# Modulated transformer block: cumulative attention mixer and packed-weight feed-forward

A Trainium2 kernel in raw Bass, and a series of changes to it. Each change is traced through the code, then its result is given.

The kernel runs two phases, `mixer` and then `ffn`, over a sequence cut into NB blocks of T = 512 columns, with D held as DT = 4 groups of 128 partitions. In each phase the sync, tensor, scalar, gpsimd and vector engines run their own instruction streams: a prologue, a `Fori` loop over blocks, and a tail, with work for later blocks interleaved into the steps `j` of the current one. Activations are split into high and low fp16 parts for the matmuls, and results collect in eight PSUM banks that several uses share. Single SBUF buffers such as `X`, `N` and `RS` are reused from block to block. Within a phase, order between engines comes from counting semaphores, whose wait values are mostly computed from the block index and the step.

## The inputs

The reference program's inputs, by name, type and shape:

~~~text
L0_attn_x: float32 [1, 4096, 512]
L0_attn_w_qkv: float32 [1536, 512]
L0_attn_w_swiglu: float32 [4096, 512]
L0_attn_w_out: float32 [512, 2048]
L0_ffn_gate_up_packed: int32 [2816, 64]
L0_ffn_gate_up_scales: float16 [4, 2816]
L0_ffn_down_packed: int32 [512, 176]
L0_ffn_down_scales: float16 [11, 512]
L0_c: float32 [1, 512]
L0_wmod: float32 [512, 3072]
~~~

## The kernel

This version passes the check below. Parts that the changes do not touch are left out, as marked.

~~~python
from contextlib import ExitStack
import concourse.bass as bass
from concourse import mybir
ALU = mybir.AluOpType
ACT = mybir.ActivationFunctionType
F32 = mybir.dt.float32
F16 = mybir.dt.float16
BF16 = mybir.dt.bfloat16
I32 = mybir.dt.int32
P = 128
def program(nc, xT, wqkvT, wswT, woutT, packed, gu_scales, down_scales, c_col, wmod, outT):
    D, S = xT.shape
    T = 512
    NB = S // T
    DT = D // P
    FT = woutT.shape[0] // P
    I_T = gu_scales.shape[1] // 2
    GU = DT * 2 * I_T * P
    QKV = 3 * DT
    LN_EPS, RMS_EPS, CUM_EPS, FFN_EPS = 1e-5, 1.1920929e-07, 1e-6, 1e-6
    xT_t = xT.rearrange("(c p) s -> p c s", p=P)
    outT_t = outT.rearrange("(c p) s -> p c s", p=P)
    h_dram = nc.dram_tensor("h_scratch", [D, S], F32, kind="Internal").ap()
    x1_dram = nc.dram_tensor("x1_scratch", [D, S], F32, kind="Internal").ap()
# ... lines 25 to 27 left out
    with whole:
        def sem(name):
            return whole.enter_context(nc.semaphore(name))
        def keep(name, shape, dt):
            return whole.enter_context(nc.sbuf_tensor(name, shape, dt))
# ... lines 33 to 35 left out
        bank = [whole.enter_context(nc.psum_tensor(f"bank{i}", [P, T], F32)) for i in range(8)]
        SA, CA, GA, SB, CB, GB = (slice(DT * i, DT * i + DT) for i in range(6))
        mixer(nc, locals())
        ffn(nc, locals())
def counts(eng, *values):
    return [n if isinstance(n, int) else eng.snap(n) for n in values]
def mixer(nc, v):
    P_, T, NB, DT, FT, QKV, S = P, v["T"], v["NB"], v["DT"], v["FT"], v["QKV"], v["S"]
    mod, ones, eps, bank = v["mod"], v["ones"], v["eps"], v["bank"]
    SA, CA, GA = v["SA"], v["CA"], v["GA"]
    GB = v["GB"]
    xT_t, h_t, x1_t = v["xT_t"], v["h_t"], v["x1_t"]
    with ExitStack() as ctx:
        def sb(name, shape, dt):
            return ctx.enter_context(nc.sbuf_tensor(name, shape, dt))
        def sem(name):
            return v["sem"]("a_" + name)
# ... lines 53 to 55 left out
        X = sb("X", [P, DT, T], F32)
        H = sb("H", [P, 2, DT, T], F16)
        K = sb("K", [P, DT, T], F32)
        V = sb("V", [P, DT, T], F32)
        Q = sb("Q", [P, DT, T], F32)
        Y = sb("Y", [P, 2, DT, T], F16)
        SQ = sb("SQ", [P, 2, T], F32)
        RS = sb("RS", [P, T], F32)
        RD = sb("RD", [P, 2, T], F32)
        G = sb("G", [P, T], F32)
        UG = sb("UG", [P, 2, 2, T], F16)
        XR = sb("XR", [P, T], F32)
        HR = sb("HR", [P, T], F32)
# ... lines 69 to 72 left out
        U_BANK, G_BANK, R_BANK, O_BANK = bank[0], bank[1], bank[2:4], bank[4:8]
        MEAN, VAR, HSQ, KSQ, QSQ = range(5)
        SLOT = [0, 1, 0, 1, 0]
        WAVE = {VAR: 0, HSQ: 1, KSQ: 2, QSQ: 3}
# ... lines 77 to 130 left out
        x1_stored = sem("x1_stored")
        def tok(b):
            return bass.ds(b * T, T)
        wq_src = v["wqkvT"].rearrange("(c p) n -> p c n", p=P)
        ws_src = v["wswT"].rearrange("(c p) n -> p c n", p=P)
        wo_src = v["woutT"].rearrange("(c p) n -> p c n", p=P)
        pieces = [(wqkv[:, :, :, n * T:(n + 1) * T], wq_src[:, :, n * T:(n + 1) * T]) for n in range(QKV * P // T)]
        pieces += [(wsw[:, :, :, n * T:(n + 1) * T], ws_src[:, :, n * T:(n + 1) * T]) for n in range(2 * FT * P // T)]
        pieces += [(wout[:, :, n * DT:(n + 1) * DT, :], wo_src[:, n * DT:(n + 1) * DT, :]) for n in range(FT // DT)]
        wmod_t = v["wmod"].rearrange("(k p) n -> p k n", p=P)
        wmod_sb = wsw[:, 1, :, :].rearrange("p c n -> p (c n)").bitcast(F32)
        HALF = 3 * DT * P
        assert DT * HALF <= DT * FT * P
        block = ctx.enter_context(nc.Block())
        @block.sync
        def _(sp):
            def load_x(b):
                if not (isinstance(b, int) and b == 0):
                    sp.wait_ge(H_low, DT * b)
                sp.dma_start(X[:], xT_t[:, :, tok(b)]).then_inc(x_loaded, 16)
            def store_h(b):
                sp.wait_ge(h_ready, DT * (b + 1))
                sp.dma_start(h_t[:, :, tok(b)], X[:]).then_inc(h_stored, 16)
            def residual(b):
                stored, = counts(sp, 16 * (b + 1))
                sp.wait_ge(h_stored, stored)
                for c in range(DT):
                    free, ready = counts(sp, 16 * (DT * b + c), DT * b + c + 1)
                    sp.wait_ge(x1_stored, free)
                    sp.dma_start(XR[:], xT_t[:, c, tok(b)]).then_inc(res_loaded, 16)
                    sp.dma_start(HR[:], h_t[:, c, tok(b)]).then_inc(res_loaded, 16)
                    sp.wait_ge(x1_ready, ready)
                    sp.dma_start(x1_t[:, c, tok(b)], XR[:]).then_inc(x1_stored, 16)
            sp.dma_start(cc[:, 0, :], v["c_col"]).then_inc(c_loaded, 16)
            load_x(0)
            for half in range(2):
                if half:
                    sp.wait_ge(mod_summed, 1)
                for k in range(DT):
                    sp.dma_start(wmod_sb[:, k * HALF:(k + 1) * HALF],
                                 wmod_t[:, k, half * HALF:(half + 1) * HALF]).then_inc(wmod_loaded, 16)
            for n, (_, src) in enumerate(pieces):
                if n == QKV * P // T + 2:
                    store_h(0)
                if n >= 2:
                    sp.wait_ge(w_low, n - 1)
                sp.dma_start(stage[n % 2][:], src).then_inc(w_loaded[n % 2], 16)
            load_x(1)
            store_h(1)
            def iteration(b, s1):
                if s1:
                    load_x(b + 2)
                    store_h(b + 2)
                residual(b)
            with sp.Fori(0, NB - 2) as b:
                iteration(b, True)
            iteration(NB - 2, False)
            iteration(NB - 1, False)
            sp.wait_ge(h_stored, 16 * NB)
            sp.wait_ge(x1_stored, 16 * DT * NB)
        @block.tensor
        def _(pe):
            def reduce(kind, b):
                slot = SLOT[kind]
                if kind == MEAN:
                    pe.wait_ge(tile_sum, 3 * (b + 1))
                else:
                    pe.wait_ge(sq_sum, 3 * (4 * b + WAVE[kind] + 1))
                if kind in (HSQ,):
                    pe.wait_ge(centred, DT * (b + 1))
                elif kind == QSQ:
                    pe.wait_ge(root, 4 * b + 2)
                elif kind == KSQ:
                    pe.wait_ge(root, 4 * b + 1)
                elif not (isinstance(b, int) and b == 0):
                    pe.wait_ge(root, 4 * b)
                nc.tensor.matmul(R_BANK[slot][:], ones[:], RS[:], start=True, stop=True).then_inc(reduced, 1)
            def three_pass(out, w, x, kt, last_kt, first=0):
                for k in range(kt):
# ... lines 210 to 213 left out
            def qkv(b, order=((1, 0), (0, 1), (2, 2))):
                pe.wait_ge(H_high, DT * (b + 1))
                pe.wait_ge(H_low, DT * (b + 1))
                n = 0
                for part, _ in order:
                    for c in range(DT):
                        out = bank[n % 2]
                        col = (part * DT + c) * P
                        if n >= 2:
                            pe.wait_ge(qkv_out, QKV * b + n - 1)
                        elif not (isinstance(b, int) and b == 0):
                            pe.wait_ge((ug_ready, g_silu)[n], FT * (b - 1))
                            pe.wait_ge(qkv_out, QKV * b)
                        three_pass(out[:], lambda pw, k: wqkv[:, pw, k, col:col + P],
                                   lambda px, k: H[:, px, k, :], DT, 0).then_inc(qkv_done, 1)
# ... lines 229 to 242 left out
            def swiglu(b, s2, s1):
                pe.wait_ge(Y_high, DT * (b + 1))
                pe.wait_ge(Y_low, DT * (b + 1))
                for j in range(FT):
                    for which, out, done, read in ((0, U_BANK, u_done, ug_ready), (1, G_BANK, g_done, g_silu)):
                        if j == 0:
                            pe.wait_ge(read, FT * b)
                            pe.wait_ge(qkv_out, QKV * (b + 2 if s2 else b + 1))
                        else:
                            pe.wait_ge(read, FT * b + j)
# ... lines 253 to 260 left out
            def iteration(b, s2, s1):
                if s2:
                    qkv(b + 1)
                swiglu(b, s2, s1)
# ... lines 265 to 270 left out
                        mm = nc.tensor.matmul(bank[4 + half][:, n:n + 1], wmod_sb[:, k * HALF + n * P:k * HALF + (n + 1) * P],
                                              cc[:, 1, k:k + 1], start=(k == 0), stop=(k == DT - 1))
                mm.then_inc(mod_summed, 1)
            for kind in (MEAN, VAR, HSQ):
                reduce(kind, 0)
            pe.wait_ge(w_low, QKV * P // T)
            pe.wait_ge(w_high, QKV * P // T)
            qkv(0)
            for kind in (MEAN, VAR, HSQ):
                reduce(kind, 1)
            pe.wait_ge(w_low, len(pieces))
            pe.wait_ge(w_high, len(pieces))
            with pe.Fori(0, NB - 2) as b:
                iteration(b, True, True)
            iteration(NB - 2, True, False)
            iteration(NB - 1, False, False)
        @block.scalar
        def _(act):
            def square(kind, b, src, ready, per, c0=0):
                use = 4 * b + WAVE[kind]
                for c in range(DT):
                    act.wait_ge(ready, per * b + c0 + c + 1)
                    if c >= 2:
                        act.wait_ge(sq_sum, 3 * use + 1)
                    elif not (isinstance(b, int) and b == 0 and kind == VAR):
                        act.wait_ge(sq_sum, 3 * use - 1 + c)
                    nc.scalar.activation(SQ[:, c % 2, :], src[:, c, :], ACT.Square).then_inc(squared, 1)
            def sqrt(kind, b):
                slot = SLOT[kind]
                use = 4 * b + WAVE[kind]
                act.wait_ge(reduced, 5 * b + kind + 1)
                if kind == VAR:
                    if not (isinstance(b, int) and b == 0):
                        act.wait_ge(k_norm, DT * b)
                elif kind == HSQ:
                    if not (isinstance(b, int) and b == 0):
                        act.wait_ge(q_norm, DT * b)
                elif kind == KSQ:
                    act.wait_ge(scaled, DT * (b + 1))
                else:
                    act.wait_ge(hn_ready, DT * (b + 1))
                nc.scalar.activation(RD[:, slot, :], R_BANK[slot][:], ACT.Sqrt,
                                     bias=eps[:, (0 if kind == VAR else 1):(1 if kind == VAR else 2)]).then_inc(root, 1)
            def s1_var(b):
                square(VAR, b, X, centred, DT)
            def s1_h(b):
                square(HSQ, b, X, h_ready, DT)
            def s1_split(b):
                for c in range(DT):
                    act.wait_ge(hn_ready, DT * b + c + 1)
                    if c == 0 and not (isinstance(b, int) and b == 0):
                        act.wait_ge(qkv_done, QKV * b)
                    nc.scalar.activation(H[:, 0, c, :], X[:, c, :], ACT.Copy).then_inc(H_high, 1)
            def copy_out(b, n, dst):
                act.wait_ge(qkv_done, QKV * b + n + 1)
                nc.scalar.activation(dst[:, n % DT, :], bank[n % 2][:], ACT.Copy).then_inc(qkv_out, 1)
            def s2_copies(b):
# ... lines 328 to 343 left out
            def s2_exp(b):
                for c in range(DT):
                    act.wait_ge(k_norm, DT * b + c + 1)
                    nc.scalar.activation(K[:, c, :], K[:, c, :], ACT.Exp).then_inc(k_exp, 1)
            def s2_sigmoid(b):
                for c in range(DT):
                    act.wait_ge(q_norm, DT * b + c + 1)
                    nc.scalar.activation(Q[:, c, :], Q[:, c, :], ACT.Sigmoid).then_inc(q_sig, 1)
# ... lines 352 to 367 left out
            def iteration(b, s2, s1):
                if s2:
                    s2_copies(b + 1)
                for j in range(FT):
                    hidden(b, j)
                    if s2 and j == 1:
                        sqrt(KSQ, b + 1)
                        sqrt(QSQ, b + 1)
                    if s2 and j == 2:
                        s2_exp(b + 1)
                    if s2 and j == 3:
                        s2_sigmoid(b + 1)
                    if s1 and j == 8:
                        s1_var(b + 2)
                    if s1 and j == 9:
                        sqrt(VAR, b + 2)
                    if s1 and j == 11:
                        s1_h(b + 2)
                    if s1 and j == 12:
                        sqrt(HSQ, b + 2)
                    if s1 and j == 14:
                        s1_split(b + 2)
                if s2:
                    s2_split(b + 1)
            def split(n):
                act.wait_ge(w_loaded[n % 2], 16 * (n // 2 + 1))
                if n == QKV * P // T:
                    act.wait_ge(mod_summed, 2)
                nc.scalar.activation(pieces[n][0][:, 0], stage[n % 2][:], ACT.Copy).then_inc(w_high, 1)
            act.wait_ge(c_loaded, 16)
            nc.scalar.activation(cc[:, 1, :], cc[:, 0, :], ACT.Silu).then_inc(c_silu, 1)
            for n in range(QKV * P // T):
                split(n)
            act.wait_ge(const_ready, 1)
# ... lines 402 to 405 left out
            s1_split(0)
            for n in range(QKV * P // T, len(pieces)):
                split(n)
            s2_copies(0)
            sqrt(KSQ, 0)
            sqrt(QSQ, 0)
            s2_exp(0)
            s2_sigmoid(0)
            s2_split(0)
            s1_var(1)
            sqrt(VAR, 1)
            s1_h(1)
            sqrt(HSQ, 1)
            s1_split(1)
            with act.Fori(0, NB - 2) as b:
                iteration(b, True, True)
            iteration(NB - 2, True, False)
            iteration(NB - 1, False, False)
        @block.gpsimd
        def _(pool):
            def add_squares(kind, b):
                use = 4 * b + WAVE[kind]
                pool.wait_ge(reduced, 5 * b + kind)
                pool.wait_ge(squared, DT * use + 2)
                nc.gpsimd.tensor_tensor(RS[:], SQ[:, 0, :], SQ[:, 1, :], ALU.add).then_inc(sq_sum, 1)
                for c in range(2, DT):
                    pool.wait_ge(squared, DT * use + c + 1)
                    pool.wait_ge(sq_sum, 3 * use + c - 1)
                    nc.gpsimd.tensor_tensor(RS[:], RS[:], SQ[:, c % 2, :], ALU.add).then_inc(sq_sum, 1)
            def add_x(b):
                pool.wait_ge(x_loaded, 16 * (b + 1))
                if not (isinstance(b, int) and b == 0):
                    pool.wait_ge(reduced, 5 * b)
                nc.gpsimd.tensor_tensor(RS[:], X[:, 0, :], X[:, 1, :], ALU.add).then_inc(tile_sum, 1)
                for c in range(2, DT):
                    pool.wait_ge(tile_sum, 3 * b + c - 1)
                    nc.gpsimd.tensor_tensor(RS[:], RS[:], X[:, c, :], ALU.add).then_inc(tile_sum, 1)
            def weigh(b):
                for c in range(DT):
                    pool.wait_ge(k_exp, DT * b + c + 1)
                    pool.wait_ge(qkv_out, QKV * (b + 1))
                    nc.gpsimd.tensor_tensor(V[:, c, :], K[:, c, :], V[:, c, :], ALU.mult).then_inc(wv_ready, 1)
            def low(b, j):
                pool.wait_ge(UG_high, FT * b + j + 1)
                nc.gpsimd.tensor_tensor(UG[:, j % 2, 1, :], G[:], UG[:, j % 2, 0, :], ALU.subtract).then_inc(UG_low, 1)
            def iteration(b, s2, s1):
                if s2:
                    add_squares(KSQ, b + 1)
                    add_squares(QSQ, b + 1)
                for j in range(FT):
                    low(b, j)
                    if s2 and j == 2:
                        weigh(b + 1)
                    if s1 and j == 6:
                        add_x(b + 2)
                    if s1 and j == 8:
                        add_squares(VAR, b + 2)
                    if s1 and j == 11:
                        add_squares(HSQ, b + 2)
            add_x(0)
            add_squares(VAR, 0)
            add_squares(HSQ, 0)
            add_squares(KSQ, 0)
            add_squares(QSQ, 0)
            weigh(0)
            add_x(1)
            add_squares(VAR, 1)
            add_squares(HSQ, 1)
            with pool.Fori(0, NB - 2) as b:
                iteration(b, True, True)
            iteration(NB - 2, True, False)
            iteration(NB - 1, False, False)
        @block.vector
        def _(dve):
            def inverse(kind, b):
                n = 4 * b + WAVE[kind] + 1
                dve.wait_ge(root, n)
                nc.vector.reciprocal(RD[:, SLOT[kind], :], RD[:, SLOT[kind], :]).then_inc(recip, 1)
                dve.wait_ge(recip, n)
            def times(dst, a, b_, done):
                nc.vector.tensor_tensor(dst, a, b_, ALU.mult).then_inc(done, 1)
            def s1_centre(b):
                dve.wait_ge(reduced, 5 * b + MEAN + 1)
                for c in range(DT):
                    nc.vector.tensor_tensor(X[:, c, :], X[:, c, :], R_BANK[SLOT[MEAN]][:], ALU.subtract).then_inc(centred, 1)
            def s1_modulate(b):
                inverse(VAR, b)
                for c in range(DT):
                    dve.wait_ge(squared, DT * (4 * b + WAVE[VAR] + 1))
                    times(X[:, c, :], X[:, c, :], RD[:, SLOT[VAR], :], scaled)
                for c in range(DT):
                    dve.wait_ge(scaled, DT * b + c + 1)
                    nc.vector.tensor_scalar(X[:, c, :], X[:, c, :], mod[:, CA][:, c:c + 1], mod[:, SA][:, c:c + 1],
                                            ALU.mult, ALU.add).then_inc(h_ready, 1)
            def s1_norm(b):
                inverse(HSQ, b)
                dve.wait_ge(h_stored, 16 * (b + 1))
                dve.wait_ge(squared, DT * (4 * b + WAVE[HSQ] + 1))
                for c in range(DT):
                    times(X[:, c, :], X[:, c, :], RD[:, SLOT[HSQ], :], hn_ready)
            def s1_low(b):
                for c in range(DT):
                    dve.wait_ge(H_high, DT * b + c + 1)
                    nc.vector.tensor_tensor(H[:, 1, c, :], X[:, c, :], H[:, 0, c, :], ALU.subtract).then_inc(H_low, 1)
            def s2_norm(b):
                inverse(KSQ, b)
# ... lines 512 to 546 left out
            def s2_low(b):
                for c in range(DT):
                    dve.wait_ge(Y_high, DT * b + c + 1)
                    nc.vector.tensor_tensor(Y[:, 1, c, :], V[:, c, :], Y[:, 0, c, :], ALU.subtract).then_inc(Y_low, 1)
# ... lines 551 to 554 left out
            def residual(b):
                dve.wait_ge(out_used, FT * (b + 1))
                for c in range(DT):
                    n = DT * b + c
                    dve.wait_ge(res_loaded, 32 * (n + 1))
                    nc.vector.tensor_tensor(HR[:], HR[:], O_BANK[c][:], ALU.add).then_inc(res_sum, 1)
                    dve.wait_ge(res_sum, n + 1)
                    nc.vector.scalar_tensor_tensor(XR[:], HR[:], mod[:, GA][:, c:c + 1], XR[:],
                                                   ALU.mult, ALU.add).then_inc(x1_ready, 1)
            def iteration(b, s2, s1):
                for j in range(FT):
                    hidden(b, j)
                    if s2 and j == 1:
                        s2_norm(b + 1)
                    if s2 and j == 3:
                        scan(b + 1, K, 0, k_exp, k_run, k_carry)
                    if s2 and j == 4:
                        scan(b + 1, V, 1, wv_ready, v_run, v_carry)
                    if s2 and j == 5:
                        s2_inverse(b + 1)
                    if s2 and j == 6:
                        s2_mean(b + 1)
                        s2_gate(b + 1)
                    if s1 and j == 7:
                        s1_centre(b + 2)
                    if s1 and j == 10:
                        s1_modulate(b + 2)
                    if s1 and j == 13:
                        s1_norm(b + 2)
                    if s1 and j == 15:
                        s1_low(b + 2)
                if s2:
                    s2_low(b + 1)
                residual(b)
# ... lines 589 to 598 left out
            nc.vector.memset(gtmp[:], 0.0).then_inc(const_ready, 1)
            for n in range(QKV * P // T):
                split(n)
            for half in range(2):
# ... lines 603 to 620 left out
            s1_low(0)
            for n in range(QKV * P // T, len(pieces)):
                split(n)
            s2_norm(0)
            scan(0, K, 0, k_exp, k_run, k_carry)
            scan(0, V, 1, wv_ready, v_run, v_carry)
            s2_inverse(0)
            s2_mean(0)
            s2_gate(0)
            s2_low(0)
            s1_centre(1)
            s1_modulate(1)
            s1_norm(1)
            s1_low(1)
            with dve.Fori(0, NB - 2) as b:
                iteration(b, True, True)
            iteration(NB - 2, True, False)
            iteration(NB - 1, False, False)
def ffn(nc, v):
    T, NB, DT, I_T, GU, D = v["T"], v["NB"], v["DT"], v["I_T"], v["GU"], v["D"]
    mod, ones, eps, bank = v["mod"], v["ones"], v["eps"], v["bank"]
    SB, CB, GB = v["SB"], v["CB"], v["GB"]
    x1_t, outT_t = v["x1_t"], v["outT_t"]
    NSUM = DT - 1
    with ExitStack() as ctx:
        def sb(name, shape, dt):
            return ctx.enter_context(nc.sbuf_tensor("f_" + name, shape, dt))
        def sem(name):
            return v["sem"]("f_" + name)
        DOWN = I_T * D
        CH = DOWN // 4
        NC = (GU + DOWN) // CH
        assert CH * NC == GU + DOWN and GU % CH == 0 and DOWN % CH == 0
        word = sb("word", [P, 2, CH], I32)
        low3 = sb("low3", [P, CH], I32)
# ... lines 656 to 666 left out
        N = sb("N", [P, DT, T], F32)
        H = sb("H", [P, 2, 2, DT, T], F16)
        SQ = sb("SQ", [P, 2, T], F32)
        SQY = sb("SQY", [P, 2, T], F32)
        RS = sb("RS", [P, T], F32)
        RSY = sb("RSY", [P, T], F32)
        RV = sb("RV", [P, T], F32)
        RY = sb("RY", [P, T], F32)
        A = sb("A", [P, 3, 4, T], F32)
        HH = sb("HH", [P, 3, 2, T], F16)
        Y = sb("Y", [P, DT, T], F32)
        X = sb("X", [P, DT, T], F32)
        EV = bank[0:3]
        R = bank[3]
        O = bank[4:8]
        def slot(j):
            return 2 if j == I_T - 1 else j % 2
        GROUPS = 2 * DT
        EV_BANK = [m % 3 for m in range(GROUPS)]
        def before(m):
            if m >= 3:
                return 0, m - 3
            return 1, max(k for k in range(GROUPS) if EV_BANK[k] == EV_BANK[m])
        lane_ready, shift_ready, words_loaded, decode = map(sem, ("lane_ready", "shift_ready", "words_loaded", "decode"))
        wordsem = [words_loaded, sem("words_loaded1")]
        words_used, decoded = sem("words_used"), sem("decoded")
        scales_loaded, scales_ready = sem("scales_loaded"), sem("scales_ready")
        n_loaded, x_sum, mean_red, centred = map(sem, ("n_loaded", "x_sum", "mean_red", "centred"))
        squared, sq_sum, var_red, var_root, var_recip = map(sem, ("squared", "sq_sum", "var_red", "var_root", "var_recip"))
        scaled, h_ready, H_high, H_low = map(sem, ("scaled", "h_ready", "H_high", "H_low"))
        group_done, by_act, by_dve = map(sem, ("group_done", "by_act", "by_dve"))
        halves, gate_silu, hid_ready = map(sem, ("halves", "gate_silu", "hid_ready"))
        HH_high, HH_low, down_used, y_copied = map(sem, ("HH_high", "HH_low", "down_used", "y_copied"))
        y_squared, y_sum, y_red, y_root, y_recip = map(sem, ("y_squared", "y_sum", "y_red", "y_root", "y_recip"))
        y_norm, res_loaded, out_ready, out_stored = map(sem, ("y_norm", "res_loaded", "out_ready", "out_stored"))
        block = ctx.enter_context(nc.Block())
        def tok(b):
            return bass.ds(b * T, T)
        def first(b):
            return isinstance(b, int) and b == 0
        def blocks(eng, iteration):
            iteration(0, 0, False, True)
            with eng.Fori(1, NB - 2, 2) as b:
                iteration(b, 1, True, True)
                iteration(b + 1, 0, True, True)
            iteration(NB - 1, 1, True, False)
        def slot_free(eng, done, b, j):
            if j < 2:
                if not first(b):
                    eng.wait_ge(done, I_T * b - 2 + j)
            elif j == I_T - 1:
                if not first(b):
                    eng.wait_ge(done, I_T * b)
            else:
                eng.wait_ge(done, I_T * b + j - 1)
        @block.sync
        def _(sp):
            sp.dma_start(gu_16[:], v["gu_scales"]).then_inc(scales_loaded, 16)
            sp.dma_start(down_row[:], v["down_scales"].to_broadcast([P, DOWN])).then_inc(scales_loaded, 16)
            sp.dma_start(N[:], x1_t[:, :, tok(0)]).then_inc(n_loaded, 16)
            for n in range(NC):
                if n >= 2:
                    sp.wait_ge(words_used, n - 1)
                for r in range(P // 8):
                    sp.dma_start(word[8 * r:8 * r + 8, n % 2, :],
                                 v["packed"][r:r + 1, n * CH:(n + 1) * CH].to_broadcast([8, CH])).then_inc(wordsem[n % 2], 16)
            def iteration(b, s, prev, nxt):
                if nxt:
                    sp.wait_ge(H_low, DT * (b + 1))
                    sp.dma_start(N[:], x1_t[:, :, tok(b + 1)]).then_inc(n_loaded, 16)
                if prev:
                    output(b - 1)
            def output(b):
                if not first(b):
                    sp.wait_ge(out_stored, 16 * b)
                sp.dma_start(X[:], x1_t[:, :, tok(b)]).then_inc(res_loaded, 16)
                sp.wait_ge(out_ready, DT * (b + 1))
                sp.dma_start(outT_t[:, :, tok(b)], X[:]).then_inc(out_stored, 16)
            blocks(sp, iteration)
            output(NB - 1)
            sp.wait_ge(out_stored, 16 * NB)
        @block.tensor
        def _(pe):
            def bank_free(means, variances, ys):
                for s, n in ((centred, means * DT), (var_root, variances), (y_root, ys)):
                    if not (isinstance(n, int) and n <= 0):
                        pe.wait_ge(s, n)
            def mean(b):
                pe.wait_ge(x_sum, NSUM * (b + 1))
                nc.tensor.matmul(R[:], ones[:], RS[:], start=True, stop=True).then_inc(mean_red, 1)
            def variance(b):
                pe.wait_ge(sq_sum, NSUM * (b + 1))
                nc.tensor.matmul(R[:], ones[:], RS[:], start=True, stop=True).then_inc(var_red, 1)
            def y_square(b):
                pe.wait_ge(y_sum, NSUM * (b + 1))
                nc.tensor.matmul(R[:], ones[:], RSY[:], start=True, stop=True).then_inc(y_red, 1)
            def down(b, j):
                pe.wait_ge(HH_high, I_T * b + j + 1)
                pe.wait_ge(HH_low, I_T * b + j + 1)
                if j == 0 and not first(b):
                    pe.wait_ge(y_copied, DT * b)
                for c in range(DT):
                    col = j * D + c * P
                    for w, part in ((down_hi, 0), (down_lo, 0), (down_hi, 1)):
                        mm = nc.tensor.matmul(O[c][:], w[:, col:col + P], HH[:, slot(j), part, :],
                                              start=(j == 0 and w is down_hi and part == 0),
                                              stop=(j == I_T - 1 and part == 1))
                mm.then_inc(down_used, 1)
            def iteration(b, s, prev, nxt):
                pe.wait_ge(H_high, DT * (b + 1))
                pe.wait_ge(H_low, DT * (b + 1))
                for j in range(I_T):
                    if nxt and j == 5:
                        bank_free(b + 2, b + 1, b)
                        variance(b + 1)
                    for m in range(GROUPS):
                        back, k = before(m)
                        if not (j == 0 and back and first(b)):
                            pe.wait_ge((by_act, by_dve)[k % 2], DT * (I_T * b + j - back) + k // 2 + 1)
                        which, g = m // DT, m % DT
                        col = (g * 2 * I_T + which * I_T + j) * P
                        for part in range(2):
                            mm = nc.tensor.matmul(EV[EV_BANK[m]][:], values[:, col:col + P], H[:, s, part, g, :],
                                                  start=part == 0, stop=part == 1)
                        mm.then_inc(group_done, 1)
                    if j >= 2:
                        down(b, j - 2)
                    elif prev:
                        down(b - 1, I_T - 2 + j)
                    if nxt and j == 1:
                        bank_free(b + 1, b + 1, b - 1)
                        mean(b + 1)
                    if prev and j == 3:
                        bank_free(b + 2 if nxt else b + 1, b + 1, b - 1)
                        y_square(b - 1)
            mean(0)
            bank_free(1, 0, 0)
            variance(0)
            pe.wait_ge(decoded, NC)
            blocks(pe, iteration)
            down(NB - 1, I_T - 2)
            down(NB - 1, I_T - 1)
            bank_free(NB, NB, NB - 1)
            y_square(NB - 1)
        @block.scalar
        def _(act):
            def squares(b, ring, src, ready, done, sums):
                for c in range(DT):
                    act.wait_ge(ready, DT * b + c + 1)
                    if c >= 2:
                        act.wait_ge(sums, NSUM * b + 1)
                    elif not first(b):
                        act.wait_ge(sums, NSUM * b)
                    nc.scalar.activation(ring[:, c % 2, :], src[:, c, :], ACT.Square).then_inc(done, 1)
            def var_sqrt(b):
                act.wait_ge(var_red, b + 1)
# ... lines 823 to 825 left out
            def y_sqrt(b):
                act.wait_ge(y_red, b + 1)
                if not first(b):
                    act.wait_ge(y_norm, DT * b)
                nc.scalar.activation(RY[:], R[:], ACT.Sqrt, bias=eps[:, 2:3]).then_inc(y_root, 1)
# ... lines 831 to 848 left out
            def silu(b, j):
                act.wait_ge(halves, 2 * (I_T * b + j) + 1)
                nc.scalar.activation(A[:, slot(j), 0, :], A[:, slot(j), 0, :], ACT.Silu).then_inc(gate_silu, 1)
            def iteration(b, s, prev, nxt):
                for j in range(I_T):
                    take(b, j, 0)
                    take(b, j, 2)
                    take(b, j, 4)
                    if j:
                        high(b, j - 1)
                    elif prev:
                        high(b - 1, I_T - 1)
                    take(b, j, 6)
                    silu(b, j)
                    if prev and j == 2:
                        squares(b - 1, SQY, Y, y_copied, y_squared, y_sum)
                    if nxt and j == 3:
                        squares(b + 1, SQ, N, centred, squared, sq_sum)
                    if j == 4:
                        if prev:
                            y_sqrt(b - 1)
                        if nxt:
                            var_sqrt(b + 1)
                    if nxt and j == 9:
                        split(b + 1, 1 - s)
            act.wait_ge(scales_loaded, 32)
            nc.scalar.activation(gu_s[:], gu_16[:], ACT.Copy).then_inc(scales_ready, 1)
            act.wait_ge(scales_ready, 1)
            squares(0, SQ, N, centred, squared, sq_sum)
            var_sqrt(0)
            split(0, 0)
# ... lines 880 to 883 left out
        @block.gpsimd
        def _(pool):
            def add_up(b, ring, rs, done, sums, reduced, reductions):
                for c in range(1, DT):
                    pool.wait_ge(done, DT * b + c + 1)
                    if c == 1:
                        if not (isinstance(reductions, int) and reductions == 0):
                            pool.wait_ge(reduced, reductions)
                        a = ring[:, 0, :]
                    else:
                        pool.wait_ge(sums, NSUM * b + c - 1)
                        a = rs[:]
                    nc.gpsimd.tensor_tensor(rs[:], a, ring[:, c % 2, :], ALU.add).then_inc(sums, 1)
            def add_x(b):
                pool.wait_ge(n_loaded, 16 * (b + 1))
                if not first(b):
                    pool.wait_ge(var_red, b)
                nc.gpsimd.tensor_tensor(RS[:], N[:, 0, :], N[:, 1, :], ALU.add).then_inc(x_sum, 1)
                for c in range(2, DT):
                    pool.wait_ge(x_sum, NSUM * b + c - 1)
                    nc.gpsimd.tensor_tensor(RS[:], RS[:], N[:, c, :], ALU.add).then_inc(x_sum, 1)
            def half(b, j, which):
                pool.wait_ge(by_dve, DT * (I_T * b + j) + 2 * which + 2)
                a = A[:, slot(j), 2 * which, :]
                nc.gpsimd.tensor_tensor(a, a, A[:, slot(j), 2 * which + 1, :], ALU.add).then_inc(halves, 1)
            def low(b, j):
                pool.wait_ge(HH_high, I_T * b + j + 1)
                nc.gpsimd.tensor_tensor(HH[:, slot(j), 1, :], A[:, slot(j), 0, :], HH[:, slot(j), 0, :],
                                        ALU.subtract).then_inc(HH_low, 1)
            def scale(b):
                pool.wait_ge(var_recip, b + 1)
                pool.wait_ge(squared, DT * (b + 1))
                for c in range(DT):
                    nc.gpsimd.tensor_tensor(N[:, c, :], N[:, c, :], RV[:], ALU.mult).then_inc(scaled, 1)
            def iteration(b, s, prev, nxt):
                for j in range(I_T):
                    half(b, j, 0)
                    if j:
                        low(b, j - 1)
                    elif prev:
                        low(b - 1, I_T - 1)
                    half(b, j, 1)
                    if nxt and j == 0:
                        add_x(b + 1)
                    if prev and j == 2:
                        add_up(b - 1, SQY, RSY, y_squared, y_sum, y_red, b - 1)
                    if nxt and j == 3:
                        add_up(b + 1, SQ, RS, squared, sq_sum, mean_red, b + 2)
                    if nxt and j == 6:
                        scale(b + 1)
            nc.gpsimd.iota(lane[:], pattern=[[0, 1]], base=0, channel_multiplier=1).then_inc(lane_ready, 1)
            add_x(0)
            add_up(0, SQ, RS, squared, sq_sum, mean_red, 1)
            scale(0)
            blocks(pool, iteration)
            low(NB - 1, I_T - 1)
            add_up(NB - 1, SQY, RSY, y_squared, y_sum, y_red, NB - 1)
        @block.vector
        def _(dve):
# ... lines 943 to 946 left out
            def inverse(b, buf, root, recip):
                dve.wait_ge(root, b + 1)
                nc.vector.reciprocal(buf[:], buf[:]).then_inc(recip, 1)
# ... lines 950 to 954 left out
            def split_low(b, s):
                for c in range(DT):
                    dve.wait_ge(H_high, DT * b + c + 1)
                    nc.vector.tensor_tensor(H[:, s, 1, c, :], N[:, c, :], H[:, s, 0, c, :], ALU.subtract).then_inc(H_low, 1)
            def take(b, j, m):
                which, g = m // DT, m % DT
# ... lines 961 to 981 left out
            def result(b):
                dve.wait_ge(res_loaded, 16 * (b + 1))
                for c in range(DT):
                    dve.wait_ge(y_norm, DT * b + c + 1)
                    nc.vector.scalar_tensor_tensor(X[:, c, :], Y[:, c, :], mod[:, GB][:, c:c + 1], X[:, c, :],
                                                   ALU.mult, ALU.add).then_inc(out_ready, 1)
            def iteration(b, s, prev, nxt):
                for j in range(I_T):
                    if prev and j == 2:
                        copy_y(b - 1)
                    if nxt and j == 2:
                        centre(b + 1)
                    take(b, j, 1)
                    if j:
                        hidden(b, j - 1)
                    elif prev:
                        hidden(b - 1, I_T - 1)
                    take(b, j, 3)
                    take(b, j, 5)
                    take(b, j, 7)
                    if j == 6:
                        if nxt:
                            inverse(b + 1, RV, var_root, var_recip)
                        if prev:
                            inverse(b - 1, RY, y_root, y_recip)
                    if prev and j == 7:
                        norm_y(b - 1)
                    if nxt and j == 8:
                        modulate(b + 1)
                    if prev and j == 9:
                        result(b - 1)
                    if nxt and j == 10:
                        split_low(b + 1, 1 - s)
# ... lines 1015 to 1020 left out
            steps = [0]
            def step(ins, hold=True):
                ins.then_inc(decode, 1)
                steps[0] += 1
                if hold:
                    dve.wait_ge(decode, steps[0])
            for n in range(NC):
# ... lines 1028 to 1037 left out
                if n * CH < GU:
                    nc.vector.tensor_tensor(values[:, n * CH:(n + 1) * CH], t1[:], t2[:], ALU.mult).then_inc(decoded, 1)
                else:
                    at = slice(n * CH - GU, (n + 1) * CH - GU)
# ... lines 1042 to 1044 left out
                    step(nc.vector.tensor_copy(down_hi[:, at], t1[:]))
                    nc.vector.tensor_tensor(down_lo[:, at], t1[:], down_hi[:, at], ALU.subtract).then_inc(decoded, 1)
                dve.wait_ge(decoded, n + 1)
            inverse(0, RV, var_root, var_recip)
            modulate(0)
# ... lines 1050 to 1056 left out
def kernel(L0_attn_x, L0_attn_w_qkv, L0_attn_w_swiglu, L0_attn_w_out, L0_ffn_gate_up_packed,
# ... lines 1058 to 1061 left out
    def groups(words):
        out, n = words.shape
        return words.T.reshape(n // 16, 16, out).transpose(1, 0, 2).reshape(16, -1)
# ... lines 1065 to 1078 left out
    args = [nc.dram_tensor(name, a.shape, mybir.dt.from_np(a.dtype), kind="ExternalInput").ap() for name, a in arrays.items()]
    D, S = arrays["xT"].shape
    outT = nc.dram_tensor("outT", (D, S), F32, kind="ExternalOutput").ap()
# ... lines 1082 to 1085 left out
~~~

## The check

Each version is built for the chip and then run in the instruction-level simulator with its race detector on. The run must end, and the outputs must be finite and agree with the reference within bounds. A version can fail by a data race (a PSUM bank conflict among them), a semaphore race, a deadlock, NaN or inf, wrong values, a read of memory that it has not written, or a refusal by the build. The simulator fills memory that was never written with NaN and refuses most reads of bytes that still belong to an earlier tile.

## Change 1, to the kernel above

~~~diff
--- before.py
+++ after.py
@@ -776,9 +776,6 @@
                 pe.wait_ge(H_high, DT * (b + 1))
                 pe.wait_ge(H_low, DT * (b + 1))
                 for j in range(I_T):
-                    if nxt and j == 5:
-                        bank_free(b + 2, b + 1, b)
-                        variance(b + 1)
                     for m in range(GROUPS):
                         back, k = before(m)
                         if not (j == 0 and back and first(b)):
@@ -799,6 +796,9 @@
                     if prev and j == 3:
                         bank_free(b + 2 if nxt else b + 1, b + 1, b - 1)
                         y_square(b - 1)
+                    if nxt and j == 4:
+                        bank_free(b + 2, b + 1, b)
+                        variance(b + 1)
             mean(0)
             bank_free(1, 0, 0)
             variance(0)
@@ -864,7 +864,7 @@
                         squares(b - 1, SQY, Y, y_copied, y_squared, y_sum)
                     if nxt and j == 3:
                         squares(b + 1, SQ, N, centred, squared, sq_sum)
-                    if j == 4:
+                    if j == 5:
                         if prev:
                             y_sqrt(b - 1)
                         if nxt:
~~~

The change moves the tensor engine's `variance(b + 1)` from the top of step `j == 5` to the end of step `j == 4`, and moves `y_sqrt` and `var_sqrt` from `j == 4` to `j == 5`. Two things are to be checked: whether `var_root` reaches `inverse` in time for `scale(b + 1)`, and whether `y_root` can reach `b` without any group issued after `variance(b + 1)`.

The scalar engine now issues `var_sqrt(b + 1)` at the end of step 5. The vector engine calls `inverse(b + 1, RV, var_root, var_recip)` in step 6, and `scale(b + 1)` in step 6 waits for `var_recip`. Nothing in the scalar engine's step 5 waits on that reciprocal, so this place stays ordered.

The end of step 4 and the top of step 5 are one point in the tensor queue, so `variance(b + 1)` still precedes step 5's eight groups. At b = 1, `bank_free(b + 2, b + 1, b)` needs `y_root` at 1, and the first call to raise it is `y_sqrt(0)`. That call now follows step 5's takes and `silu(1, 5)`. The first take there wants group 8 * (I_T + 5) + 1, while `group_done` stands at 8 * (I_T + 5). `silu` needs `halves` at 2 * (I_T + 5) + 1, and `half(1, 5, 0)` needs `by_dve` at 4 * (I_T + 5) + 2; the groups issued allow 4 * (I_T + 5).

The tensor engine waits for `y_sqrt(0)`, and `y_sqrt(0)` waits for groups behind `variance(2)`. Neither can move.

Verdict: it deadlocks.

Result: the version deadlocked.

~~~text
DeadlockException: Deadlock detected!
simulate(): machine quiescent with 7 timeline(s) still parked — deadlock:
  Core 0: PE waits for ACT, ACT waits for PE.
  The program has branches, so an instruction said to be still to come may never run.
  Core 0: PE is stuck at I-5885 (EventSemaphore, just before kernel.py:759): f_y_root (Sem190) is 0 and must be >= 1. ACT I-7677 (Activation, kernel.py:830) would add 1, but comes 14 instructions after I-7652, where ACT is stuck; 3 more instructions would add to it.
  Core 0: ACT is stuck at I-7652 (EventSemaphore, just before kernel.py:843): f_group_done (Sem177) is 128 and must be >= 129. PE I-5607 (Matmult, kernel.py:786) adds 1 on each pass of its loop, and PE is stuck in that loop at I-5885; 263 more instructions would add to it.
[cut]
~~~

## Change 2, to the kernel above

~~~diff
--- before.py
+++ after.py
@@ -802,7 +802,6 @@
             mean(0)
             bank_free(1, 0, 0)
             variance(0)
-            pe.wait_ge(decoded, NC)
             blocks(pe, iteration)
             down(NB - 1, I_T - 2)
             down(NB - 1, I_T - 1)
~~~

The change removes the tensor engine's wait for `decoded` to reach `NC` before `blocks(pe, iteration)`. Two things are to be checked: whether the `H_low` wait in the first `iteration` implies that every chunk of `values` has been written, and whether all writes to `down_hi` and `down_lo` are ordered before the first `down` reads them.

`decoded` rises once per chunk: on the write to `values` while `n * CH < GU`, otherwise on the write to `down_lo`. GU is twice DOWN and CH is `DOWN // 4`, so NC is 12, eight chunks and four. The loop body ends with `dve.wait_ge(decoded, n + 1)`, so at n = 11 the vector queue stands until all 12 writes have completed; the Trainium skill's PSUM page says an engine-attached update fires on completion. `inverse(0, RV, var_root, var_recip)` and `modulate(0)` follow. Only `split_low` raises `H_low`, on that queue, and for block 0 it reads the `N` that `modulate(0)` finishes. `pe.wait_ge(H_low, DT * (b + 1))` needs 4 at b = 0, so every group reads finished `values`.

`down_hi` is written through `step`, which waits on `decode` before `down_lo` is formed, and `down_lo` carries the chunk's `decoded`. `down(0, 0)` is issued at j = 2, behind the same `H_low` wait. `mean(0)` and `variance(0)` read only `ones` and `RS`. The removed wait ordered nothing further.

Verdict: it passes the check.

Result: the version passed the check.

## Change 3, to the kernel above

~~~diff
--- before.py
+++ after.py
@@ -182,7 +182,8 @@
                     load_x(b + 2)
                     store_h(b + 2)
                 residual(b)
-            with sp.Fori(0, NB - 2) as b:
+            iteration(0, True)
+            with sp.Fori(1, NB - 2) as b:
                 iteration(b, True)
             iteration(NB - 2, False)
             iteration(NB - 1, False)
@@ -280,7 +281,8 @@
                 reduce(kind, 1)
             pe.wait_ge(w_low, len(pieces))
             pe.wait_ge(w_high, len(pieces))
-            with pe.Fori(0, NB - 2) as b:
+            iteration(0, True, True)
+            with pe.Fori(1, NB - 2) as b:
                 iteration(b, True, True)
             iteration(NB - 2, True, False)
             iteration(NB - 1, False, False)
@@ -417,7 +419,8 @@
             s1_h(1)
             sqrt(HSQ, 1)
             s1_split(1)
-            with act.Fori(0, NB - 2) as b:
+            iteration(0, True, True)
+            with act.Fori(1, NB - 2) as b:
                 iteration(b, True, True)
             iteration(NB - 2, True, False)
             iteration(NB - 1, False, False)
@@ -471,7 +474,8 @@
             add_x(1)
             add_squares(VAR, 1)
             add_squares(HSQ, 1)
-            with pool.Fori(0, NB - 2) as b:
+            iteration(0, True, True)
+            with pool.Fori(1, NB - 2) as b:
                 iteration(b, True, True)
             iteration(NB - 2, True, False)
             iteration(NB - 1, False, False)
@@ -632,7 +636,8 @@
             s1_modulate(1)
             s1_norm(1)
             s1_low(1)
-            with dve.Fori(0, NB - 2) as b:
+            iteration(0, True, True)
+            with dve.Fori(1, NB - 2) as b:
                 iteration(b, True, True)
             iteration(NB - 2, True, False)
             iteration(NB - 1, False, False)
@@ -706,7 +711,9 @@
             return isinstance(b, int) and b == 0
         def blocks(eng, iteration):
             iteration(0, 0, False, True)
-            with eng.Fori(1, NB - 2, 2) as b:
+            iteration(1, 1, True, True)
+            iteration(2, 0, True, True)
+            with eng.Fori(3, NB - 2, 2) as b:
                 iteration(b, 1, True, True)
                 iteration(b + 1, 0, True, True)
             iteration(NB - 1, 1, True, False)
~~~

The change peels the first pass off each `Fori` loop in `mixer` and in `ffn`'s `blocks`, issuing those blocks with integer indices. Two things are to be checked: whether the peeled passes and `eng.Fori(3, NB - 2, 2)` together cover each block once with the right `s` half of `H`, and whether tests for an integer `b` equal to 0 drop only waits already satisfied.

In `mixer` each of the five engines issues block 0, then `Fori(1, NB - 2)` for blocks 1 to NB - 3, then NB - 2 and NB - 1. In `blocks` the straight calls are block 0 with `s` 0, block 1 with 1 and block 2 with 0. The loop then takes b = 3, 5, up to NB - 3 with 1 and b + 1 with 0, and block NB - 1 gets 1. Every block occurs once, odd blocks read half 1, and `split_low(b + 1, 1 - s)` fills the half that the next block reads.

The peeled mixer pass hands `load_x`, `square`, `sqrt`, `add_x` and `s1_split` the indices 1 or 2, so their tests keep every wait. In `ffn`, `iteration(1, 1, True, True)` passes b - 1 = 0. There `squares` drops `y_sum` at NSUM * 0, `y_sqrt` drops `y_norm` at DT * 0, `add_up` drops `y_red` at 0, `bank_free` drops `y_root` at 0, and the sync engine's `output` drops `out_stored` at 16 * 0. A semaphore is never below 0, so no ordering is lost.

Verdict: it passes the check.

Result: the version passed the check.

## Change 4, to the kernel above

~~~diff
--- before.py
+++ after.py
@@ -776,9 +776,6 @@
                 pe.wait_ge(H_high, DT * (b + 1))
                 pe.wait_ge(H_low, DT * (b + 1))
                 for j in range(I_T):
-                    if nxt and j == 5:
-                        bank_free(b + 2, b + 1, b)
-                        variance(b + 1)
                     for m in range(GROUPS):
                         back, k = before(m)
                         if not (j == 0 and back and first(b)):
@@ -799,10 +796,13 @@
                     if prev and j == 3:
                         bank_free(b + 2 if nxt else b + 1, b + 1, b - 1)
                         y_square(b - 1)
+                    if nxt and j == 4:
+                        bank_free(b + 2, b + 1, b)
+                        variance(b + 1)
+            pe.wait_ge(decoded, NC)
             mean(0)
             bank_free(1, 0, 0)
             variance(0)
-            pe.wait_ge(decoded, NC)
             blocks(pe, iteration)
             down(NB - 1, I_T - 2)
             down(NB - 1, I_T - 1)
@@ -864,7 +864,7 @@
                         squares(b - 1, SQY, Y, y_copied, y_squared, y_sum)
                     if nxt and j == 3:
                         squares(b + 1, SQ, N, centred, squared, sq_sum)
-                    if j == 4:
+                    if j == 5:
                         if prev:
                             y_sqrt(b - 1)
                         if nxt:
~~~

The change moves `variance(b + 1)` to the end of `j == 4`, moves `y_sqrt` and `var_sqrt` to `j == 5`, and places the `decoded` wait before `mean(0)`. Two things are to be checked: whether `decoded` can reach `NC` without `mean_red` or `var_red`, and whether `y_root` can reach `b` without any group issued after `variance(b + 1)`.

`mean(0)` now stands behind `pe.wait_ge(decoded, NC)`, and NC is 12. On the vector queue the decode loop is followed directly by `inverse(0, RV, var_root, var_recip)`. That needs `var_root` at 1, so it needs `variance(0)`, which `bank_free(1, 0, 0)` holds until `centred` is 4. Centring is vector work, so block 0's must be issued before `inverse`, and hence before the last chunk's `decoded` increment. It subtracts the mean that `mean(0)` leaves in `R`, and so needs `mean_red` at 1. The circle closes: the tensor engine waits for the twelfth `decoded`, that write stands behind block 0's centring, the centring waits for `mean_red`, and `mean(0)` stands behind the tensor engine's wait.

The second place holds another fault. At b = 1, `variance(2)` needs `y_root` at 1, but `y_sqrt(0)` now follows `silu(1, 5)`, whose groups are issued after `variance(2)`. The prologue comes before `blocks(pe, iteration)`, so the `decoded` wait stops the tensor engine first.

Verdict: it deadlocks.

Result: the version deadlocked.

~~~text
DeadlockException: Deadlock detected!
simulate(): machine quiescent with 16 timeline(s) still parked — deadlock:
  core 0 I-4950: parked on SemWait { wait: SyncWait { sync_type: semaphore, id: 160, ant_name: Some("f_words_used"), wait_mode: sem_ge_imm, wait_value: Some(1), wait_reg: None }, receive_overhead_ns: 0 }
  core 0 I-5184: parked on SemWait { wait: SyncWait { sync_type: semaphore, id: 161, ant_name: Some("f_decoded"), wait_mode: sem_ge_imm, wait_value: Some(12), wait_reg: None }, receive_overhead_ns: 12 }
  core 0 I-7238: parked on SemWait { wait: SyncWait { sync_type: semaphore, id: 167, ant_name: Some("f_centred"), wait_mode: sem_ge_imm, wait_value: Some(1), wait_reg: None }, receive_overhead_ns: 8 }
[cut]
~~~

## Change 5, to the kernel above

~~~diff
--- before.py
+++ after.py
@@ -145,9 +145,12 @@
         @block.sync
         def _(sp):
             def load_x(b):
+                low, stored = counts(sp, DT * b, 16 * b)
+                src = xT_t[:, :, tok(b)]
                 if not (isinstance(b, int) and b == 0):
-                    sp.wait_ge(H_low, DT * b)
-                sp.dma_start(X[:], xT_t[:, :, tok(b)]).then_inc(x_loaded, 16)
+                    sp.wait_ge(H_low, low)
+                    sp.wait_ge(h_stored, stored)
+                sp.dma_start(X[:], src).then_inc(x_loaded, 16)
             def store_h(b):
                 sp.wait_ge(h_ready, DT * (b + 1))
                 sp.dma_start(h_t[:, :, tok(b)], X[:]).then_inc(h_stored, 16)
~~~

The change makes `load_x` compute its wait counts and source slice first, and adds a wait for `h_stored` to reach `16 * b` before loading `X`. Two things are to be checked: whether every `store_h` that this `h_stored` count needs is issued before the wait, and whether `low`, `stored` and `src` hold the values of the current `b` on each loop pass.

`store_h(0)` is issued in the weight loop at n = 5, since `QKV * P // T` is 3, and `load_x(1)` comes after that loop needing `h_stored` at 16. `store_h(1)` follows it. Inside `iteration(b, True)`, `load_x(b + 2)` needs 16 * (b + 2), and the stores of blocks 0 to b + 1 were all issued earlier on the sync queue: b + 2 stores of 16 each. The count is reachable. It is also already implied, because `s1_norm(b + 1)` waits for `h_stored` at 16 * (b + 2) before it raises `hn_ready`, which `s1_split` needs for `H_high` and `s1_low` in turn needs for `H_low`.

`counts` returns an integer unchanged and calls `eng.snap(n)` otherwise. The call sits in `load_x`, which the loop body issues, so the snapshot is taken on each pass: `low` is 4 * (b + 2) and `stored` is 16 * (b + 2). `src` is the same `xT_t[:, :, tok(b)]` slice, starting at column 512 * (b + 2), and no line between it and `dma_start` changes the index. The load reads the right block.

Verdict: it passes the check.

Result: the version passed the check.

## Change 6, to the kernel above

~~~diff
--- before.py
+++ after.py
@@ -170,8 +170,6 @@
                     sp.dma_start(wmod_sb[:, k * HALF:(k + 1) * HALF],
                                  wmod_t[:, k, half * HALF:(half + 1) * HALF]).then_inc(wmod_loaded, 16)
             for n, (_, src) in enumerate(pieces):
-                if n == QKV * P // T + 2:
-                    store_h(0)
                 if n >= 2:
                     sp.wait_ge(w_low, n - 1)
                 sp.dma_start(stage[n % 2][:], src).then_inc(w_loaded[n % 2], 16)
@@ -799,10 +797,13 @@
                     if prev and j == 3:
                         bank_free(b + 2 if nxt else b + 1, b + 1, b - 1)
                         y_square(b - 1)
+                    if nxt and j == 4:
+                        bank_free(b + 2, b + 1, b)
+                        variance(b + 1)
+            pe.wait_ge(decoded, NC)
             mean(0)
             bank_free(1, 0, 0)
             variance(0)
-            pe.wait_ge(decoded, NC)
             blocks(pe, iteration)
             down(NB - 1, I_T - 2)
             down(NB - 1, I_T - 1)
~~~

The change removes `store_h(0)` from the weight-loading loop, adds a `variance(b + 1)` at the end of `j == 4` beside the one at `j == 5`, and moves the `decoded` wait before `mean(0)`. Two things are to be checked: whether `var_red` advances once per block as `var_sqrt` and `add_x` count it, and whether `h_stored` reaches `16 * (b + 1)` for each `s1_norm`.

The `variance(b + 1)` at step 5 remains, so each pass with `nxt` raises `var_red` twice. After iteration 0 it stands at 3, the count that `var_sqrt(2)` waits for, so that call may read `R` before `variance(2)` writes it. The early `decoded` wait also blocks `mean(0)`, since block 0's centring, which needs that mean, precedes the last chunk. Both faults lie in `ffn`, which follows `mixer`.

`h_stored` rises only in `store_h`, and the first call left is `store_h(1)`, after the whole weight loop. The vector engine does `split(n)` for n = 0, 1, 2, leaving `w_low` at 3. `split(3)` comes after `s1_low(0)`, which needs `H_high`, hence `s1_split(0)`, hence `hn_ready` from `s1_norm(0)`. `s1_norm(0)` waits for `h_stored` at 16.

On the sync queue, n = 5 waits for `w_low` at 4. So the sync engine waits for `split(3)`, the vector engine waits for a store, and the next store stands behind the sync engine's wait. The tensor engine is held in `qkv(0)` on `H_high`, so `ffn` is never reached.

Verdict: it deadlocks.

Result: the version deadlocked.

~~~text
DeadlockException: Deadlock detected!
simulate(): machine quiescent with 10 timeline(s) still parked — deadlock:
  Core 0: DVE waits for SP, SP waits for DVE.
  The program has branches, so an instruction said to be still to come may never run.
  Core 0: DVE is stuck at I-4160 (EventSemaphore, just before kernel.py:484): a_h_stored (Sem123) is 0 and must be >= 16. SP I-94 (DMACopy, kernel.py:153) would add 16, but comes 11 instructions after I-72, where SP is stuck; 1 more instruction would add to it.
  Core 0: SP is stuck at I-72 (DMACopy, kernel.py:175): a_w_low (Sem112) is 3 and must be >= 4. DVE I-4174 (TensorTensor, kernel.py:589) would add 1, but comes 9 instructions after I-4160, where DVE is stuck; 11 more instructions would add to it.
[cut]
~~~
